# A change to a kernel

A Trainium2 kernel in raw Bass. Each change is traced through the code before it is run; then its result is given, and at the end why.

## The kernel

This version passes the check below.

~~~python
from contextlib import ExitStack
import numpy as np
import concourse.bass as bass
from concourse import mybir
F32 = mybir.dt.float32
I32 = mybir.dt.int32
ALU = mybir.AluOpType
ACT = mybir.ActivationFunctionType
P = 128
TABLES = 26
N = TABLES + 1
B = 2048
TILE_COUNT = B // P
GROUP = 256
GROUPS = B // GROUP
TILES = GROUP // P
SLOTS = 2 * TILES
HALF = N // 2
UNITS = HALF + 1
CHUNKS = -(-UNITS // 4)
H1, H2 = 512, 256
H1_CHUNKS, H2_CHUNKS = H1 // P, H2 // P
BLOCK = 4
BLOCK_COLS = BLOCK * N
TILE_BLOCKS = P // BLOCK
GROUP_BLOCKS = GROUP // BLOCK
BANK_BLOCKS = 512 // BLOCK_COLS
ROUND_BLOCKS = 2 * BANK_BLOCKS
TILE_ROUNDS = TILE_BLOCKS // ROUND_BLOCKS
ROUNDS = TILES * TILE_ROUNDS
PER_BANK = 4
TILE_BANKS = -(-N // PER_BANK)
TRANSPOSE_USES = TILES * TILE_BANKS
MLP_USES = H1_CHUNKS + H2_CHUNKS + 1
WIDE = 32
def dlrm_tower(nc, dense, ids, tables, w1_dense, w1_again, w1_units, b1, w2, b2, w3, identity, late_rows, y):
    ctx = ExitStack()
    with ctx:
        def sb(name, shape, dtype):
            return ctx.enter_context(nc.sbuf_tensor(name, shape, dtype))
        def ps(name, shape):
            return ctx.enter_context(nc.psum_tensor(name, shape, F32))
        def sem(name):
            return ctx.enter_context(nc.semaphore(name))
        identity_sb = sb("identity_sb", [P, P], F32)
        late_sb = sb("late_sb", [P, HALF], I32)
        w1d_sb = sb("w1d_sb", [P, H1], F32)
        w1a_sb = sb("w1a_sb", [P, H1], F32)
        w1u_sb = sb("w1u_sb", [P, CHUNKS, H1], F32)
        w2_sb = sb("w2_sb", [P, H1_CHUNKS, H2], F32)
        w3_sb = sb("w3_sb", [P, H2_CHUNKS], F32)
        b1_sb = sb("b1_sb", [P, H1_CHUNKS], F32)
        b2_sb = sb("b2_sb", [P, H2_CHUNKS], F32)
        ids_sb = sb("ids_sb", [P, SLOTS, TABLES], I32)
        rows = sb("rows", [P, SLOTS, N, P], F32)
        embed_t = sb("embed_t", [P, SLOTS, P, WIDE], F32)
        units = sb("units", [P, UNITS, GROUP_BLOCKS], F32)
        packed = sb("packed", [P, CHUNKS, BLOCK, GROUP_BLOCKS], F32)
        hidden1 = sb("hidden1", [P, H1_CHUNKS, GROUP], F32)
        hidden2 = sb("hidden2", [P, H2_CHUNKS, GROUP], F32)
        y_sb = sb("y_sb", [1, B], F32)
        transpose_ps = ps("transpose_ps", [P, 2, PER_BANK, P])
        gram_ps = ps("gram_ps", [P, 4, 512])
        mlp_ps = ps("mlp_ps", [P, 2, 512])
        weights_loaded = sem("weights_loaded")
        const_loaded = sem("const_loaded")
        ids_loaded = [sem(f"ids_loaded{i}") for i in range(SLOTS)]
        gathered = [sem(f"gathered{i}") for i in range(SLOTS)]
        dense_loaded = [sem(f"dense_loaded{i}") for i in range(SLOTS)]
        padding_zeroed = sem("padding_zeroed")
        w1_summed = sem("w1_summed")
        gathers_begun = sem("gathers_begun")
        rounds_begun = sem("rounds_begun")
        transposed = sem("transposed")
        embed_even = sem("embed_even")
        embed_odd = sem("embed_odd")
        gram_ready = sem("gram_ready")
        late_copied = sem("late_copied")
        early_copied = sem("early_copied")
        units_packed = sem("units_packed")
        mlp_ready = sem("mlp_ready")
        mlp_copied = sem("mlp_copied")
        y_stored = sem("y_stored")
        PACK_DMAS = 16
        GATHERS = 16 * TABLES
        def features(u):
            return range(PER_BANK * u, min(N, PER_BANK * (u + 1)))
        def gram_slot(i):
            b = 2 * (i % 2)
            return gram_ps[:, b:b + 2, 0:BANK_BLOCKS * BLOCK_COLS].rearrange("p a (q s m) -> p a q s m", s=BLOCK, m=N)
        def unit_slot(s, r, first, last):
            at = units[32 * s:32 * s + 32, first:last, r * ROUND_BLOCKS:(r + 1) * ROUND_BLOCKS]
            return at.rearrange("p k (a q) -> p a q k", a=2)
        block = ctx.enter_context(nc.Block())
        @block.sync
        def _(sp):
            def load_tile(i, slot, first):
                t = SLOTS * i + slot
                if not first:
                    sp.wait_ge(gathered[slot], GATHERS * i)
                    sp.wait_ge(transposed, TILE_BANKS * (SLOTS * (i - 1) + slot + 1))
                sp.dma_start(ids_sb[:, slot, :], ids[bass.ds(t * P, P), :]).then_inc(ids_loaded[slot], 16)
                sp.dma_start(rows[:, slot, 0, :], dense[bass.ds(t * P, P), :]).then_inc(dense_loaded[slot], 16)
            def pack(g):
                sp.wait_ge(early_copied, ROUNDS * (g + 1))
                for s in range(BLOCK):
                    for j in range(4):
                        some = len(range(j, UNITS, 4))
                        sp.dma_start(packed[32 * j:32 * j + 32, 0:some, s, :],
                                     units[32 * s:32 * s + 32, j:UNITS:4, :]).then_inc(units_packed, 16)
            for slot in range(SLOTS):
                load_tile(0, slot, True)
            sp.dma_start(identity_sb[:, :], identity).then_inc(const_loaded, 16)
            sp.dma_start(late_sb[:, :], late_rows).then_inc(const_loaded, 16)
            sp.dma_start(w1d_sb[:, :], w1_dense).then_inc(weights_loaded, 16)
            sp.dma_start(w1a_sb[:, :], w1_again).then_inc(weights_loaded, 16)
            sp.dma_start(w1u_sb[:, 0:CHUNKS - 1, :],
                         w1_units[0:(CHUNKS - 1) * P, :].rearrange("(c p) h -> p c h", p=P)).then_inc(weights_loaded, 16)
            sp.dma_start(w1u_sb[0:64, CHUNKS - 1, :], w1_units[(CHUNKS - 1) * P:, :]).then_inc(weights_loaded, 16)
            sp.dma_start(b1_sb[:, :], b1).then_inc(weights_loaded, 16)
            sp.dma_start(w2_sb[:, :, :], w2.rearrange("(c p) h -> p c h", p=P)).then_inc(weights_loaded, 16)
            sp.dma_start(b2_sb[:, :], b2).then_inc(weights_loaded, 16)
            sp.dma_start(w3_sb[:, :], w3).then_inc(weights_loaded, 16)
            with sp.Fori(0, GROUPS // 2 - 1) as i:
                for half in range(2):
                    for slot in range(half * TILES, (half + 1) * TILES):
                        load_tile(i + 1, slot, False)
                    pack(2 * i + half)
            pack(GROUPS - 2)
            pack(GROUPS - 1)
            sp.wait_ge(mlp_copied, MLP_USES * GROUPS + 1)
            sp.dma_start(y.rearrange("(a b) c -> a (b c)", a=1), y_sb[0:1, :]).then_inc(y_stored, 16)
            sp.wait_ge(y_stored, 16)
        @block.gpsimd
        def _(pool):
            def gather(i, slot):
                pool.wait_ge(ids_loaded[slot], 16 * (i + 1))
                pool.sem_inc(gathers_begun, 1)
                for f in range(TABLES):
                    nc.gpsimd.indirect_dma_start(
                        rows[:, slot, 1 + f, :], None, tables[f],
                        bass.IndirectOffsetOnAxis(ids_sb[:, slot, f:f + 1], 0)).then_inc(gathered[slot], 16)
            with pool.Fori(0, TILE_COUNT // SLOTS) as i:
                for slot in range(SLOTS):
                    gather(i, slot)
        def copy_transposes(copy, t2, u, buf):
            f = features(u)
            bank = (t2 * TILE_BANKS + u) % 2
            out = embed_t[:, buf * TILES + t2, :, f[0]:f[-1] + 1].rearrange("p b n -> p n b")
            return copy(out, transpose_ps[:, bank, 0:len(f), :])
        @block.scalar
        def _(act):
            def embed_copies(g, buf):
                for v in range(TRANSPOSE_USES // 2):
                    use = 2 * v
                    act.wait_ge(transposed, TRANSPOSE_USES * g + use + 1)
                    copy_transposes(nc.scalar.copy, use // TILE_BANKS, use % TILE_BANKS, buf).then_inc(embed_even, 1)
            def mlp_copies(g):
                for m in range(MLP_USES):
                    act.wait_ge(mlp_ready, MLP_USES * g + m + 1)
                    src = mlp_ps[:, m % 2, 0:GROUP]
                    if m < H1_CHUNKS:
                        nc.scalar.activation(hidden1[:, m, :], src, ACT.Relu, bias=b1_sb[:, m:m + 1]).then_inc(mlp_copied, 1)
                    elif m < H1_CHUNKS + H2_CHUNKS:
                        c = m - H1_CHUNKS
                        nc.scalar.activation(hidden2[:, c, :], src, ACT.Relu, bias=b2_sb[:, c:c + 1]).then_inc(mlp_copied, 1)
                    else:
                        out = y_sb[0:1, bass.ds(g * GROUP, GROUP)].rearrange("p (q s) -> p s q", s=BLOCK)
                        nc.scalar.copy(out, src[0:1, :].rearrange("p (s q) -> p s q", s=BLOCK)).then_inc(mlp_copied, 1)
            def late_columns(g):
                for r in range(ROUNDS):
                    act.wait_ge(gram_ready, ROUNDS * g + r + 1)
                    for s in range(BLOCK):
                        last = nc.scalar.copy(unit_slot(s, r, 0, UNITS),
                                              gram_slot(r)[32 * s:32 * s + 32, :, :, s, HALF:N])
                    last.then_inc(late_copied, 1)
            act.sem_inc(mlp_copied, 1)
            act.wait_ge(weights_loaded, 16 * 8)
            embed_copies(0, 0)
            late_columns(0)
            with act.Fori(0, GROUPS // 2 - 1) as i:
                for half in range(2):
                    g = 2 * i + 1 + half
                    embed_copies(g, 1 - half)
                    mlp_copies(g - 1)
                    late_columns(g)
            embed_copies(GROUPS - 1, 1)
            mlp_copies(GROUPS - 2)
            late_columns(GROUPS - 1)
            mlp_copies(GROUPS - 1)
        @block.vector
        def _(dve):
            def embed_copies(g, buf):
                for v in range(TRANSPOSE_USES // 2):
                    use = 2 * v + 1
                    dve.wait_ge(transposed, TRANSPOSE_USES * g + use + 1)
                    copy_transposes(nc.vector.tensor_copy, use // TILE_BANKS, use % TILE_BANKS, buf).then_inc(embed_odd, 1)
            def early_columns(g):
                for r in range(ROUNDS):
                    dve.wait_ge(late_copied, ROUNDS * g + r + 1)
                    dve.sem_inc(rounds_begun, 1)
                    for s in range(BLOCK):
                        rows_taken = late_sb[32 * s:32 * s + 32, None, None, :].to_broadcast([32, 2, BANK_BLOCKS, HALF])
                        last = nc.vector.copy_predicated(unit_slot(s, r, 1, UNITS), rows_taken,
                                                         gram_slot(r)[32 * s:32 * s + 32, :, :, s, 0:HALF])
                    last.then_inc(early_copied, 1)
            dve.wait_ge(const_loaded, 32)
            for slot in range(SLOTS):
                last = nc.vector.memset(embed_t[:, slot, :, N:WIDE], 0.0)
            last.then_inc(padding_zeroed, 1)
            embed_copies(0, 0)
            dve.wait_ge(weights_loaded, 16 * 8)
            nc.vector.tensor_tensor(w1d_sb[:, :], w1d_sb[:, :], w1a_sb[:, :], ALU.add).then_inc(w1_summed, 1)
            early_columns(0)
            with dve.Fori(0, GROUPS // 2 - 1) as i:
                for half in range(2):
                    g = 2 * i + 1 + half
                    embed_copies(g, 1 - half)
                    early_columns(g)
            embed_copies(GROUPS - 1, 1)
            early_columns(GROUPS - 1)
        @block.tensor
        def _(pe):
            def transposes(pair, buf, first):
                g = 2 * pair + buf
                for t2 in range(TILES):
                    slot = buf * TILES + t2
                    pe.wait_ge(dense_loaded[slot], 16 * (pair + 1))
                    pe.wait_ge(gathered[slot], GATHERS * (pair + 1))
                    for u in range(TILE_BANKS):
                        use = t2 * TILE_BANKS + u
                        if not (first and use < 2):
                            pe.wait_ge((embed_even, embed_odd)[use % 2], TRANSPOSE_USES // 2 * g + use // 2)
                        for i, f in enumerate(features(u)):
                            last = nc.tensor.transpose(transpose_ps[:, use % 2, i, :], rows[:, slot, f, :], identity_sb[:, :])
                        last.then_inc(transposed, 1)
            def grams(g, buf, first):
                for r in range(ROUNDS):
                    if r % TILE_ROUNDS == 0:
                        done = (r // TILE_ROUNDS + 1) * TILE_BANKS
                        pe.wait_ge(embed_even, TRANSPOSE_USES // 2 * g + (done + 1) // 2)
                        pe.wait_ge(embed_odd, TRANSPOSE_USES // 2 * g + done // 2)
                    if not (first and r < 2):
                        pe.wait_ge(early_copied, ROUNDS * g + r - 1)
                    slot = buf * TILES + r // TILE_ROUNDS
                    for i in range(ROUND_BLOCKS):
                        b = (r % TILE_ROUNDS) * ROUND_BLOCKS + i
                        at = (i % BANK_BLOCKS) * BLOCK_COLS
                        last = nc.tensor.matmul(gram_ps[:, 2 * (r % 2) + i // BANK_BLOCKS, at:at + BLOCK_COLS],
                                                embed_t[:, slot, b * BLOCK:(b + 1) * BLOCK, :],
                                                embed_t[:, slot, b * BLOCK:(b + 1) * BLOCK, 0:N],
                                                start=True, stop=True)
                    last.then_inc(gram_ready, 1)
            def dense_columns(buf):
                whole = embed_t[:, buf * TILES:(buf + 1) * TILES, :, 0]
                return whole.rearrange("p t (q s) -> p s t q", s=BLOCK)
            def mlp(g, buf):
                pe.wait_ge(units_packed, 16 * PACK_DMAS * (g + 1))
                for m in range(MLP_USES):
                    out = mlp_ps[:, m % 2, 0:GROUP]
                    need = {H1_CHUNKS: H1_CHUNKS, H1_CHUNKS + H2_CHUNKS: H1_CHUNKS + H2_CHUNKS}.get(m, max(m - 1, 0))
                    pe.wait_ge(mlp_copied, MLP_USES * g + need + 1)
                    if m < H1_CHUNKS:
                        h = slice(m * P, (m + 1) * P)
                        for c in range(CHUNKS):
                            k = P if c < CHUNKS - 1 else 64
                            nc.tensor.matmul(out, w1u_sb[0:k, c, h], packed[0:k, c, :, :], start=(c == 0), stop=False)
                        last = nc.tensor.matmul(out, w1d_sb[:, h], dense_columns(buf), start=False, stop=True)
                    elif m < H1_CHUNKS + H2_CHUNKS:
                        h = slice((m - H1_CHUNKS) * P, (m - H1_CHUNKS + 1) * P)
                        for c in range(H1_CHUNKS):
                            last = nc.tensor.matmul(out, w2_sb[:, c, h], hidden1[:, c, :], start=(c == 0), stop=(c == H1_CHUNKS - 1))
                    else:
                        for c in range(H2_CHUNKS):
                            last = nc.tensor.matmul(out[0:1, :], w3_sb[:, c:c + 1], hidden2[:, c, :],
                                                    start=(c == 0), stop=(c == H2_CHUNKS - 1))
                    last.then_inc(mlp_ready, 1)
            pe.wait_ge(const_loaded, 32)
            transposes(0, 0, True)
            pe.wait_ge(padding_zeroed, 1)
            grams(0, 0, True)
            pe.wait_ge(w1_summed, 1)
            pe.wait_ge(weights_loaded, 16 * 8)
            with pe.Fori(0, GROUPS // 2 - 1) as i:
                for half in range(2):
                    g, buf = 2 * i + 1 + half, 1 - half
                    transposes(i + half, buf, False)
                    mlp(g - 1, 1 - buf)
                    grams(g, buf, False)
            transposes(GROUPS // 2 - 1, 1, False)
            mlp(GROUPS - 2, 0)
            grams(GROUPS - 1, 1, False)
            mlp(GROUPS - 1, 1)
def unit_rows():
    def pair(i, j):
        i, j = min(i, j), max(i, j)
        return P + i * N - i * (i + 1) // 2 + (j - i - 1)
    seen, rows = set(), -np.ones((UNITS, 32), int)
    for k in range(UNITS):
        for n in range(N):
            m = k - 1 if k and k <= n < k + HALF else HALF + k
            if n != m and pair(n, m) not in seen:
                seen.add(pair(n, m))
                rows[k, n] = pair(n, m)
    assert len(seen) == N * (N - 1) // 2
    return rows.reshape(-1)
def by_partition(x):
    return np.ascontiguousarray(x.reshape(-1, P).T)
def kernel(**inputs):
    import concourse.bacc as bacc
    from concourse.bass_utils import run_bass_kernel_spmd
    a = {name: np.asarray(x) for name, x in inputs.items()}
    pairs = P + N * (N - 1) // 2
    w1 = a["W_top1"]
    where = unit_rows()
    w1_units = np.zeros((UNITS * 32, H1), w1.dtype)
    w1_units[where >= 0] = w1[where[where >= 0]]
    late = np.zeros((BLOCK, 32, HALF), np.int32)
    for k in range(1, UNITS):
        late[:, k:k + HALF, k - 1] = 1
    given = {
        "dense": a["r_dense_features"], "ids": a["ids"],
        **{f"table{f}": a[f"tbl_{f}"] for f in range(TABLES)},
        "w1_dense": np.ascontiguousarray(w1[0:P]), "w1_again": np.ascontiguousarray(w1[pairs:]), "w1_units": w1_units,
        "b1": by_partition(a["b_top1"]), "w2": a["W_top2"], "b2": by_partition(a["b_top2"]), "w3": by_partition(a["W_top3"]),
        "identity": np.eye(P, dtype=np.float32), "late_rows": late.reshape(P, HALF),
    }
    nc = bacc.Bacc("TRN2", target_bir_lowering=False, num_devices=1)
    aps = {n: nc.dram_tensor(n, x.shape, mybir.dt.from_np(x.dtype), kind="ExternalInput").ap() for n, x in given.items()}
    y = nc.dram_tensor("y", (B, 1), F32, kind="ExternalOutput").ap()
    tables = [aps.pop(f"table{f}") for f in range(TABLES)]
    dlrm_tower(nc, tables=tables, y=y, **aps)
    result = run_bass_kernel_spmd(nc, [given], core_ids=[0])
    return result.results[0]["y"]
~~~

## The check

Each version is built for the chip and then run in the instruction-level simulator with its race detector on. The run must end, and the outputs must be finite and agree with the reference within bounds. A version can fail by a data race, a semaphore race, a deadlock, NaN or inf, wrong values, a read of memory that it has not written, or a refusal by the build. The simulator fills memory that was never written with NaN and refuses most reads of bytes that still belong to an earlier tile.

## Change 1, to the kernel above

~~~diff
--- before.py
+++ after.py
@@ -3,6 +3,7 @@
 import concourse.bass as bass
 from concourse import mybir
 F32 = mybir.dt.float32
+F32R = mybir.dt.float32r
 I32 = mybir.dt.int32
 ALU = mybir.AluOpType
 ACT = mybir.ActivationFunctionType
@@ -10,6 +11,17 @@
 TABLES = 26
 N = TABLES + 1
 B = 2048
+HOT_ROWS = 1000
+HOT = 7
+ROWS = [1000, 125000, 12500, 1250, 12500, 1000, 1250, 1000, 1000, 1000, 12500, 1000, 1250, 1250, 1250, 1000, 1000,
+        12500, 1250, 1250, 1000, 1000, 1250, 1000, 1250, 12500]
+HOT_TABLES = [f for f in range(TABLES) if ROWS[f] == HOT_ROWS][:HOT]
+GATHERED_TABLES = [f for f in range(TABLES) if f not in HOT_TABLES]
+GATHERED = len(GATHERED_TABLES)
+FEATURES = [0] + [1 + f for f in GATHERED_TABLES + HOT_TABLES]
+HOT_FEATURE = 1 + GATHERED
+HOT_P = 125
+HOT_STEPS = HOT_ROWS // HOT_P
 TILE_COUNT = B // P
 GROUP = 256
 GROUPS = B // GROUP
@@ -25,15 +37,16 @@
 TILE_BLOCKS = P // BLOCK
 GROUP_BLOCKS = GROUP // BLOCK
 BANK_BLOCKS = 512 // BLOCK_COLS
-ROUND_BLOCKS = 2 * BANK_BLOCKS
+ROUND_BLOCKS = BANK_BLOCKS
 TILE_ROUNDS = TILE_BLOCKS // ROUND_BLOCKS
 ROUNDS = TILES * TILE_ROUNDS
 PER_BANK = 4
-TILE_BANKS = -(-N // PER_BANK)
+TILE_BANKS = -(-HOT_FEATURE // PER_BANK)
 TRANSPOSE_USES = TILES * TILE_BANKS
+HOT_AFTER = [[7 - 2 * i for i in reversed(range(HOT // 2))], [7 - 2 * i for i in reversed(range(HOT - HOT // 2))]]
 MLP_USES = H1_CHUNKS + H2_CHUNKS + 1
 WIDE = 32
-def dlrm_tower(nc, dense, ids, tables, w1_dense, w1_again, w1_units, b1, w2, b2, w3, identity, late_rows, y):
+def dlrm_tower(nc, dense, ids, hot_ids, row_numbers, tables, w1_dense, w1_again, w1_units, b1, w2, b2, w3, identity, late_rows, y):
     ctx = ExitStack()
     with ctx:
         def sb(name, shape, dtype):
@@ -45,28 +58,48 @@
         identity_sb = sb("identity_sb", [P, P], F32)
         late_sb = sb("late_sb", [P, HALF], I32)
         w1d_sb = sb("w1d_sb", [P, H1], F32)
-        w1a_sb = sb("w1a_sb", [P, H1], F32)
         w1u_sb = sb("w1u_sb", [P, CHUNKS, H1], F32)
         w2_sb = sb("w2_sb", [P, H1_CHUNKS, H2], F32)
         w3_sb = sb("w3_sb", [P, H2_CHUNKS], F32)
         b1_sb = sb("b1_sb", [P, H1_CHUNKS], F32)
         b2_sb = sb("b2_sb", [P, H2_CHUNKS], F32)
         ids_sb = sb("ids_sb", [P, SLOTS, TABLES], I32)
-        rows = sb("rows", [P, SLOTS, N, P], F32)
+        rows = sb("rows", [P, TILES, HOT_FEATURE, P], F32)
+        hot_ids_sb = sb("hot_ids_sb", [P, B], F32R)
+        selector = sb("selector", [P, HOT, HOT_P], F32R)
+        row_numbers_sb = sb("row_numbers_sb", [HOT_P, HOT_STEPS], F32)
+        table_hi = sb("table_hi", [HOT_P, HOT, HOT_STEPS, P], F32R)
+        table_lo = sb("table_lo", [HOT_P, HOT, HOT_STEPS, P], F32R)
+        one_hot = sb("one_hot", [HOT_P, 2, HOT_STEPS, GROUP], F32R)
         embed_t = sb("embed_t", [P, SLOTS, P, WIDE], F32)
-        units = sb("units", [P, UNITS, GROUP_BLOCKS], F32)
+        units = sb("units", [P, 2, UNITS, GROUP_BLOCKS], F32)
         packed = sb("packed", [P, CHUNKS, BLOCK, GROUP_BLOCKS], F32)
         hidden1 = sb("hidden1", [P, H1_CHUNKS, GROUP], F32)
         hidden2 = sb("hidden2", [P, H2_CHUNKS, GROUP], F32)
         y_sb = sb("y_sb", [1, B], F32)
+        raw_tables = [packed[0:HOT_P].rearrange("p c s q -> p (c s q)").rearrange("p (j d) -> p j d", d=P),
+                      hidden1[0:HOT_P].rearrange("p c b -> p (c b)").rearrange("p (j d) -> p j d", d=P)]
+        w1a_sb = hidden2[:, :, :].rearrange("p c b -> p (c b)")
         transpose_ps = ps("transpose_ps", [P, 2, PER_BANK, P])
-        gram_ps = ps("gram_ps", [P, 4, 512])
+        gram_ps = ps("gram_ps", [P, 2, 512])
+        hot_ids_ps = ps("hot_ids_ps", [P, 512])
+        hot_ps = ps("hot_ps", [P, 512])
         mlp_ps = ps("mlp_ps", [P, 2, 512])
         weights_loaded = sem("weights_loaded")
         const_loaded = sem("const_loaded")
         ids_loaded = [sem(f"ids_loaded{i}") for i in range(SLOTS)]
-        gathered = [sem(f"gathered{i}") for i in range(SLOTS)]
-        dense_loaded = [sem(f"dense_loaded{i}") for i in range(SLOTS)]
+        gathered = [[sem(f"gathered{i}_{u}") for u in range(TILE_BANKS)] for i in range(TILES)]
+        dense_loaded = [sem(f"dense_loaded{i}") for i in range(TILES)]
+        raw_loaded = [sem(f"raw_loaded{i}") for i in range(2)]
+        hi_split = sem("hi_split")
+        lo_split = sem("lo_split")
+        hot_ids_zeroed = sem("hot_ids_zeroed")
+        hot_ids_loaded = sem("hot_ids_loaded")
+        selector_ready = sem("selector_ready")
+        hot_ids_ready = sem("hot_ids_ready")
+        one_hot_ready = sem("one_hot_ready")
+        hot_ready = sem("hot_ready")
+        hot_copied = sem("hot_copied")
         padding_zeroed = sem("padding_zeroed")
         w1_summed = sem("w1_summed")
         gathers_begun = sem("gathers_begun")
@@ -82,38 +115,48 @@
         mlp_copied = sem("mlp_copied")
         y_stored = sem("y_stored")
         PACK_DMAS = 16
-        GATHERS = 16 * TABLES
         def features(u):
-            return range(PER_BANK * u, min(N, PER_BANK * (u + 1)))
+            return range(PER_BANK * u, min(HOT_FEATURE, PER_BANK * (u + 1)))
+        def gathers(u):
+            return [f for f in features(u) if f > 0]
         def gram_slot(i):
-            b = 2 * (i % 2)
-            return gram_ps[:, b:b + 2, 0:BANK_BLOCKS * BLOCK_COLS].rearrange("p a (q s m) -> p a q s m", s=BLOCK, m=N)
-        def unit_slot(s, r, first, last):
-            at = units[32 * s:32 * s + 32, first:last, r * ROUND_BLOCKS:(r + 1) * ROUND_BLOCKS]
-            return at.rearrange("p k (a q) -> p a q k", a=2)
+            return gram_ps[:, i % 2, 0:BANK_BLOCKS * BLOCK_COLS].rearrange("p (q s m) -> p q s m", s=BLOCK, m=N)
+        def unit_slot(buf, s, r, first, last):
+            at = units[32 * s:32 * s + 32, buf, first:last, r * ROUND_BLOCKS:(r + 1) * ROUND_BLOCKS]
+            return at.rearrange("p k q -> p q k")
         block = ctx.enter_context(nc.Block())
         @block.sync
         def _(sp):
-            def load_tile(i, slot, first):
-                t = SLOTS * i + slot
-                if not first:
-                    sp.wait_ge(gathered[slot], GATHERS * i)
-                    sp.wait_ge(transposed, TILE_BANKS * (SLOTS * (i - 1) + slot + 1))
+            def load_ids(t, slot):
                 sp.dma_start(ids_sb[:, slot, :], ids[bass.ds(t * P, P), :]).then_inc(ids_loaded[slot], 16)
-                sp.dma_start(rows[:, slot, 0, :], dense[bass.ds(t * P, P), :]).then_inc(dense_loaded[slot], 16)
-            def pack(g):
+            def load_dense(t, t2):
+                sp.dma_start(rows[:, t2, 0, :], dense[bass.ds(t * P, P), :]).then_inc(dense_loaded[t2], 16)
+            def load_hot_table(k):
+                if k >= 2:
+                    sp.wait_ge(lo_split, k - 1)
+                sp.dma_start(raw_tables[k % 2], tables[HOT_TABLES[k]].rearrange("(p j) d -> p j d", p=HOT_P)).then_inc(
+                    raw_loaded[k % 2], 16)
+            def pack(g, buf):
                 sp.wait_ge(early_copied, ROUNDS * (g + 1))
                 for s in range(BLOCK):
                     for j in range(4):
                         some = len(range(j, UNITS, 4))
                         sp.dma_start(packed[32 * j:32 * j + 32, 0:some, s, :],
-                                     units[32 * s:32 * s + 32, j:UNITS:4, :]).then_inc(units_packed, 16)
-            for slot in range(SLOTS):
-                load_tile(0, slot, True)
+                                     units[32 * s:32 * s + 32, buf, j:UNITS:4, :]).then_inc(units_packed, 16)
+            load_ids(0, 0)
             sp.dma_start(identity_sb[:, :], identity).then_inc(const_loaded, 16)
+            sp.dma_start(row_numbers_sb[:, :], row_numbers).then_inc(const_loaded, 16)
+            load_hot_table(0)
+            load_hot_table(1)
+            for slot in range(1, SLOTS):
+                load_ids(slot, slot)
+            for t2 in range(TILES):
+                load_dense(t2, t2)
             sp.dma_start(late_sb[:, :], late_rows).then_inc(const_loaded, 16)
+            for k in range(2, HOT):
+                load_hot_table(k)
             sp.dma_start(w1d_sb[:, :], w1_dense).then_inc(weights_loaded, 16)
-            sp.dma_start(w1a_sb[:, :], w1_again).then_inc(weights_loaded, 16)
+            sp.dma_start(w1a_sb, w1_again).then_inc(weights_loaded, 16)
             sp.dma_start(w1u_sb[:, 0:CHUNKS - 1, :],
                          w1_units[0:(CHUNKS - 1) * P, :].rearrange("(c p) h -> p c h", p=P)).then_inc(weights_loaded, 16)
             sp.dma_start(w1u_sb[0:64, CHUNKS - 1, :], w1_units[(CHUNKS - 1) * P:, :]).then_inc(weights_loaded, 16)
@@ -123,26 +166,42 @@
             sp.dma_start(w3_sb[:, :], w3).then_inc(weights_loaded, 16)
             with sp.Fori(0, GROUPS // 2 - 1) as i:
                 for half in range(2):
-                    for slot in range(half * TILES, (half + 1) * TILES):
-                        load_tile(i + 1, slot, False)
-                    pack(2 * i + half)
-            pack(GROUPS - 2)
-            pack(GROUPS - 1)
+                    g = 2 * i + half
+                    for t2 in range(TILES):
+                        sp.wait_ge(transposed, TRANSPOSE_USES * g + TILE_BANKS * (t2 + 1))
+                        load_dense(TILES * (g + 1) + t2, t2)
+                        load_ids(TILES * (g + 2) + t2, half * TILES + t2)
+                    pack(g, half)
+            for t2 in range(TILES):
+                sp.wait_ge(transposed, TRANSPOSE_USES * (GROUPS - 2) + TILE_BANKS * (t2 + 1))
+                load_dense(TILES * (GROUPS - 1) + t2, t2)
+            pack(GROUPS - 2, 0)
+            pack(GROUPS - 1, 1)
             sp.wait_ge(mlp_copied, MLP_USES * GROUPS + 1)
             sp.dma_start(y.rearrange("(a b) c -> a (b c)", a=1), y_sb[0:1, :]).then_inc(y_stored, 16)
             sp.wait_ge(y_stored, 16)
         @block.gpsimd
         def _(pool):
-            def gather(i, slot):
+            def gather(i, slot, first):
+                t2 = slot % TILES
                 pool.wait_ge(ids_loaded[slot], 16 * (i + 1))
-                pool.sem_inc(gathers_begun, 1)
-                for f in range(TABLES):
-                    nc.gpsimd.indirect_dma_start(
-                        rows[:, slot, 1 + f, :], None, tables[f],
-                        bass.IndirectOffsetOnAxis(ids_sb[:, slot, f:f + 1], 0)).then_inc(gathered[slot], 16)
-            with pool.Fori(0, TILE_COUNT // SLOTS) as i:
+                for u in range(TILE_BANKS):
+                    if not first:
+                        pool.wait_ge(transposed, TILE_BANKS * (SLOTS * i + slot - TILES) + u + 1)
+                        pool.sem_inc(gathers_begun, 1)
+                    for f in gathers(u):
+                        table = GATHERED_TABLES[f - 1]
+                        nc.gpsimd.indirect_dma_start(
+                            rows[:, t2, f, :], None, tables[table],
+                            bass.IndirectOffsetOnAxis(ids_sb[:, slot, table:table + 1], 0)).then_inc(gathered[t2][u], 16)
+            gather(0, 0, True)
+            pool.wait_ge(hot_ids_zeroed, 1)
+            nc.gpsimd.dma_start(hot_ids_sb[0:HOT, :], hot_ids).then_inc(hot_ids_loaded, 16)
+            for slot in range(1, SLOTS):
+                gather(0, slot, slot < TILES)
+            with pool.Fori(1, TILE_COUNT // SLOTS) as i:
                 for slot in range(SLOTS):
-                    gather(i, slot)
+                    gather(i, slot, False)
         def copy_transposes(copy, t2, u, buf):
             f = features(u)
             bank = (t2 * TILE_BANKS + u) % 2
@@ -150,9 +209,10 @@
             return copy(out, transpose_ps[:, bank, 0:len(f), :])
         @block.scalar
         def _(act):
-            def embed_copies(g, buf):
-                for v in range(TRANSPOSE_USES // 2):
-                    use = 2 * v
+            def embed_copies(g, buf, t2):
+                for use in range(t2 * TILE_BANKS, (t2 + 1) * TILE_BANKS):
+                    if use % 2:
+                        continue
                     act.wait_ge(transposed, TRANSPOSE_USES * g + use + 1)
                     copy_transposes(nc.scalar.copy, use // TILE_BANKS, use % TILE_BANKS, buf).then_inc(embed_even, 1)
             def mlp_copies(g):
@@ -167,90 +227,142 @@
                     else:
                         out = y_sb[0:1, bass.ds(g * GROUP, GROUP)].rearrange("p (q s) -> p s q", s=BLOCK)
                         nc.scalar.copy(out, src[0:1, :].rearrange("p (s q) -> p s q", s=BLOCK)).then_inc(mlp_copied, 1)
-            def late_columns(g):
-                for r in range(ROUNDS):
-                    act.wait_ge(gram_ready, ROUNDS * g + r + 1)
-                    for s in range(BLOCK):
-                        last = nc.scalar.copy(unit_slot(s, r, 0, UNITS),
-                                              gram_slot(r)[32 * s:32 * s + 32, :, :, s, HALF:N])
-                    last.then_inc(late_copied, 1)
+            def late_columns(g, buf, r):
+                act.wait_ge(gram_ready, ROUNDS * g + r + 1)
+                for s in range(BLOCK):
+                    last = nc.scalar.copy(unit_slot(buf, s, r, 0, UNITS), gram_slot(r)[32 * s:32 * s + 32, :, s, HALF:N])
+                last.then_inc(late_copied, 1)
+            def hot_copy(g, k, buf):
+                act.wait_ge(hot_ready, HOT * g + k + 1)
+                out = embed_t[:, buf * TILES:(buf + 1) * TILES, :, HOT_FEATURE + k]
+                nc.scalar.copy(out, hot_ps[:, 0:GROUP].rearrange("p (t b) -> p t b", t=TILES)).then_inc(hot_copied, 1)
+            def group(g, buf, mlp_before, hot_next):
+                hot = iter(range(HOT))
+                for t2 in range(TILES):
+                    embed_copies(g, buf, t2)
+                    for r in range(TILE_ROUNDS):
+                        late_columns(g, buf, t2 * TILE_ROUNDS + r)
+                        if hot_next and r in HOT_AFTER[t2]:
+                            hot_copy(g + 1, next(hot), 1 - buf)
+                    if mlp_before and t2 == 0:
+                        mlp_copies(g - 1)
             act.sem_inc(mlp_copied, 1)
+            for k in range(HOT):
+                act.wait_ge(raw_loaded[k % 2], 16 * (k // 2 + 1))
+                nc.scalar.copy(table_hi[:, k], raw_tables[k % 2]).then_inc(hi_split, 1)
+                hot_copy(0, k, 0)
+            group(0, 0, False, True)
             act.wait_ge(weights_loaded, 16 * 8)
-            embed_copies(0, 0)
-            late_columns(0)
             with act.Fori(0, GROUPS // 2 - 1) as i:
                 for half in range(2):
-                    g = 2 * i + 1 + half
-                    embed_copies(g, 1 - half)
-                    mlp_copies(g - 1)
-                    late_columns(g)
-            embed_copies(GROUPS - 1, 1)
-            mlp_copies(GROUPS - 2)
-            late_columns(GROUPS - 1)
+                    group(2 * i + 1 + half, 1 - half, True, True)
+            group(GROUPS - 1, 1, True, False)
             mlp_copies(GROUPS - 1)
         @block.vector
         def _(dve):
-            def embed_copies(g, buf):
-                for v in range(TRANSPOSE_USES // 2):
-                    use = 2 * v + 1
+            def embed_copies(g, buf, t2):
+                for use in range(t2 * TILE_BANKS, (t2 + 1) * TILE_BANKS):
+                    if use % 2 == 0:
+                        continue
                     dve.wait_ge(transposed, TRANSPOSE_USES * g + use + 1)
                     copy_transposes(nc.vector.tensor_copy, use // TILE_BANKS, use % TILE_BANKS, buf).then_inc(embed_odd, 1)
-            def early_columns(g):
-                for r in range(ROUNDS):
-                    dve.wait_ge(late_copied, ROUNDS * g + r + 1)
-                    dve.sem_inc(rounds_begun, 1)
-                    for s in range(BLOCK):
-                        rows_taken = late_sb[32 * s:32 * s + 32, None, None, :].to_broadcast([32, 2, BANK_BLOCKS, HALF])
-                        last = nc.vector.copy_predicated(unit_slot(s, r, 1, UNITS), rows_taken,
-                                                         gram_slot(r)[32 * s:32 * s + 32, :, :, s, 0:HALF])
-                    last.then_inc(early_copied, 1)
-            dve.wait_ge(const_loaded, 32)
+            def early_columns(g, buf, r):
+                dve.wait_ge(late_copied, ROUNDS * g + r + 1)
+                dve.sem_inc(rounds_begun, 1)
+                for s in range(BLOCK):
+                    rows_taken = late_sb[32 * s:32 * s + 32, None, :].to_broadcast([32, BANK_BLOCKS, HALF])
+                    last = nc.vector.copy_predicated(unit_slot(buf, s, r, 1, UNITS), rows_taken,
+                                                     gram_slot(r)[32 * s:32 * s + 32, :, s, 0:HALF])
+                last.then_inc(early_copied, 1)
+            def make_one_hot(g, k, buf, first):
+                i = HOT * g + k
+                if not first:
+                    dve.wait_ge(hot_ready, i - 1)
+                dve.wait_ge(hot_ids_ready, i + 1)
+                ids_over = hot_ids_ps[0:HOT_P, None, 0:GROUP].to_broadcast([HOT_P, HOT_STEPS, GROUP])
+                numbers_over = row_numbers_sb[:, :, None].to_broadcast([HOT_P, HOT_STEPS, GROUP])
+                nc.vector.tensor_tensor(one_hot[:, (HOT * buf + k) % 2], ids_over, numbers_over, ALU.is_equal).then_inc(
+                    one_hot_ready, 1)
+            def group(g, buf, hot_next):
+                hot = iter(range(1, HOT))
+                for t2 in range(TILES):
+                    embed_copies(g, buf, t2)
+                    if hot_next and t2 == 0:
+                        make_one_hot(g + 1, 0, 1 - buf, False)
+                    for r in range(TILE_ROUNDS):
+                        early_columns(g, buf, t2 * TILE_ROUNDS + r)
+                        if hot_next and r in HOT_AFTER[t2]:
+                            for k in [k for k in [next(hot, HOT)] if k < HOT]:
+                                make_one_hot(g + 1, k, 1 - buf, False)
+            nc.vector.memset(hot_ids_sb[:, :].bitcast(F32), 0.0).then_inc(hot_ids_zeroed, 1)
+            dve.wait_ge(const_loaded, 16 * 3)
+            nc.vector.tensor_copy(selector[:, :, :], identity_sb[:, 0:HOT, None].to_broadcast([P, HOT, HOT_P])).then_inc(
+                selector_ready, 1)
             for slot in range(SLOTS):
                 last = nc.vector.memset(embed_t[:, slot, :, N:WIDE], 0.0)
             last.then_inc(padding_zeroed, 1)
-            embed_copies(0, 0)
+            make_one_hot(0, 0, 0, True)
+            for k in range(HOT):
+                dve.wait_ge(hi_split, k + 1)
+                nc.vector.tensor_tensor(table_lo[:, k], raw_tables[k % 2], table_hi[:, k].bitcast(F32),
+                                        ALU.subtract).then_inc(lo_split, 1)
+                if k + 1 < HOT:
+                    make_one_hot(0, k + 1, 0, k == 0)
+            group(0, 0, True)
             dve.wait_ge(weights_loaded, 16 * 8)
-            nc.vector.tensor_tensor(w1d_sb[:, :], w1d_sb[:, :], w1a_sb[:, :], ALU.add).then_inc(w1_summed, 1)
-            early_columns(0)
+            nc.vector.tensor_tensor(w1d_sb[:, :], w1d_sb[:, :], w1a_sb, ALU.add).then_inc(w1_summed, 1)
             with dve.Fori(0, GROUPS // 2 - 1) as i:
-                for half in range(2):
-                    g = 2 * i + 1 + half
-                    embed_copies(g, 1 - half)
-                    early_columns(g)
-            embed_copies(GROUPS - 1, 1)
-            early_columns(GROUPS - 1)
+                group(2 * i + 1, 1, True)
+                group(2 * i + 2, 0, True)
+            group(GROUPS - 1, 1, False)
         @block.tensor
         def _(pe):
-            def transposes(pair, buf, first):
-                g = 2 * pair + buf
-                for t2 in range(TILES):
-                    slot = buf * TILES + t2
-                    pe.wait_ge(dense_loaded[slot], 16 * (pair + 1))
-                    pe.wait_ge(gathered[slot], GATHERS * (pair + 1))
-                    for u in range(TILE_BANKS):
-                        use = t2 * TILE_BANKS + u
-                        if not (first and use < 2):
-                            pe.wait_ge((embed_even, embed_odd)[use % 2], TRANSPOSE_USES // 2 * g + use // 2)
-                        for i, f in enumerate(features(u)):
-                            last = nc.tensor.transpose(transpose_ps[:, use % 2, i, :], rows[:, slot, f, :], identity_sb[:, :])
-                        last.then_inc(transposed, 1)
-            def grams(g, buf, first):
-                for r in range(ROUNDS):
+            def transposes(g, t2, first):
+                pe.wait_ge(dense_loaded[t2], 16 * (g + 1))
+                for u in range(TILE_BANKS):
+                    use = t2 * TILE_BANKS + u
+                    pe.wait_ge(gathered[t2][u], 16 * len(gathers(u)) * (g + 1))
+                    if not (first and use < 2):
+                        pe.wait_ge((embed_even, embed_odd)[use % 2], TRANSPOSE_USES // 2 * g + use // 2)
+                    for i, f in enumerate(features(u)):
+                        last = nc.tensor.transpose(transpose_ps[:, use % 2, i, :], rows[:, t2, f, :], identity_sb[:, :])
+                    last.then_inc(transposed, 1)
+            def broadcast_ids(g, k):
+                nc.tensor.matmul(hot_ids_ps[0:HOT_P, 0:GROUP], selector[:, k, :], hot_ids_sb[:, bass.ds(g * GROUP, GROUP)],
+                                 start=True, stop=True).then_inc(hot_ids_ready, 1)
+            def look_up(g, k, buf, first=False):
+                i = HOT * g + k
+                pe.wait_ge(one_hot_ready, i + 1)
+                if k + 1 < HOT:
+                    broadcast_ids(g, k + 1)
+                if not first:
+                    pe.wait_ge(hot_copied, i)
+                parts = [(table, j) for j in range(HOT_STEPS) for table in (table_hi, table_lo)]
+                for table, j in parts:
+                    last = nc.tensor.matmul(hot_ps[:, 0:GROUP], table[:, k, j, :], one_hot[:, (HOT * buf + k) % 2, j, :],
+                                            start=(j == 0 and table is table_hi),
+                                            stop=(j == HOT_STEPS - 1 and table is table_lo))
+                last.then_inc(hot_ready, 1)
+            def grams(g, t2, buf, first, hot):
+                for r in range(t2 * TILE_ROUNDS, (t2 + 1) * TILE_ROUNDS):
                     if r % TILE_ROUNDS == 0:
-                        done = (r // TILE_ROUNDS + 1) * TILE_BANKS
+                        done = (t2 + 1) * TILE_BANKS
                         pe.wait_ge(embed_even, TRANSPOSE_USES // 2 * g + (done + 1) // 2)
                         pe.wait_ge(embed_odd, TRANSPOSE_USES // 2 * g + done // 2)
+                        pe.wait_ge(hot_copied, HOT * (g + 1))
                     if not (first and r < 2):
                         pe.wait_ge(early_copied, ROUNDS * g + r - 1)
-                    slot = buf * TILES + r // TILE_ROUNDS
+                    slot = buf * TILES + t2
                     for i in range(ROUND_BLOCKS):
                         b = (r % TILE_ROUNDS) * ROUND_BLOCKS + i
-                        at = (i % BANK_BLOCKS) * BLOCK_COLS
-                        last = nc.tensor.matmul(gram_ps[:, 2 * (r % 2) + i // BANK_BLOCKS, at:at + BLOCK_COLS],
+                        at = i * BLOCK_COLS
+                        last = nc.tensor.matmul(gram_ps[:, r % 2, at:at + BLOCK_COLS],
                                                 embed_t[:, slot, b * BLOCK:(b + 1) * BLOCK, :],
                                                 embed_t[:, slot, b * BLOCK:(b + 1) * BLOCK, 0:N],
                                                 start=True, stop=True)
                     last.then_inc(gram_ready, 1)
+                    if hot and r % TILE_ROUNDS in HOT_AFTER[t2]:
+                        look_up(g + 1, next(hot), 1 - buf)
             def dense_columns(buf):
                 whole = embed_t[:, buf * TILES:(buf + 1) * TILES, :, 0]
                 return whole.rearrange("p t (q s) -> p s t q", s=BLOCK)
@@ -275,21 +387,30 @@
                             last = nc.tensor.matmul(out[0:1, :], w3_sb[:, c:c + 1], hidden2[:, c, :],
                                                     start=(c == 0), stop=(c == H2_CHUNKS - 1))
                     last.then_inc(mlp_ready, 1)
-            pe.wait_ge(const_loaded, 32)
-            transposes(0, 0, True)
+            def group(g, buf, first, mlp_before, hot_next):
+                hot = iter(range(HOT)) if hot_next else None
+                for t2 in range(TILES):
+                    transposes(g, t2, first)
+                    if hot_next and t2 == 0:
+                        broadcast_ids(g + 1, 0)
+                    grams(g, t2, buf, first, hot)
+                    if mlp_before and t2 == 0:
+                        mlp(g - 1, 1 - buf)
+            pe.wait_ge(const_loaded, 16 * 3)
+            pe.wait_ge(selector_ready, 1)
+            pe.wait_ge(hot_ids_loaded, 16)
+            broadcast_ids(0, 0)
+            for k in range(HOT):
+                pe.wait_ge(lo_split, k + 1)
+                look_up(0, k, 0, first=(k == 0))
             pe.wait_ge(padding_zeroed, 1)
-            grams(0, 0, True)
+            group(0, 0, True, False, True)
             pe.wait_ge(w1_summed, 1)
             pe.wait_ge(weights_loaded, 16 * 8)
             with pe.Fori(0, GROUPS // 2 - 1) as i:
                 for half in range(2):
-                    g, buf = 2 * i + 1 + half, 1 - half
-                    transposes(i + half, buf, False)
-                    mlp(g - 1, 1 - buf)
-                    grams(g, buf, False)
-            transposes(GROUPS // 2 - 1, 1, False)
-            mlp(GROUPS - 2, 0)
-            grams(GROUPS - 1, 1, False)
+                    group(2 * i + 1 + half, 1 - half, False, True, True)
+            group(GROUPS - 1, 1, False, True, False)
             mlp(GROUPS - 1, 1)
 def unit_rows():
     def pair(i, j):
@@ -299,9 +420,10 @@
     for k in range(UNITS):
         for n in range(N):
             m = k - 1 if k and k <= n < k + HALF else HALF + k
-            if n != m and pair(n, m) not in seen:
-                seen.add(pair(n, m))
-                rows[k, n] = pair(n, m)
+            row = pair(FEATURES[n], FEATURES[m]) if n != m else -1
+            if row not in seen | {-1}:
+                seen.add(row)
+                rows[k, n] = row
     assert len(seen) == N * (N - 1) // 2
     return rows.reshape(-1)
 def by_partition(x):
@@ -319,7 +441,8 @@
     for k in range(1, UNITS):
         late[:, k:k + HALF, k - 1] = 1
     given = {
-        "dense": a["r_dense_features"], "ids": a["ids"],
+        "dense": a["r_dense_features"], "ids": a["ids"], "hot_ids": np.ascontiguousarray(a["ids"].T[HOT_TABLES]),
+        "row_numbers": np.arange(HOT_ROWS, dtype=np.float32).reshape(HOT_P, HOT_STEPS),
         **{f"table{f}": a[f"tbl_{f}"] for f in range(TABLES)},
         "w1_dense": np.ascontiguousarray(w1[0:P]), "w1_again": np.ascontiguousarray(w1[pairs:]), "w1_units": w1_units,
         "b1": by_partition(a["b_top1"]), "w2": a["W_top2"], "b2": by_partition(a["b_top2"]), "w3": by_partition(a["W_top3"]),
~~~

### Trace

1. The diff in order.
- Constants: `HOT_TABLES`, `FEATURES`, `HOT_P = 125`. `ROUND_BLOCKS` becomes 4, `TILE_ROUNDS` 8, `ROUNDS` 16, `TILE_BANKS` 5, `TRANSPOSE_USES` 10.
- Buffers: `rows` shrinks to two tiles of 20 features. F32R tensors are added, `units` is doubled, `raw_tables` aliases `packed` and `hidden1`, `w1a_sb` aliases `hidden2`. `gram_ps` becomes two banks, and `hot_ids_ps` and `hot_ps` are new.
- Semaphores: `gathered` per tile and bank, plus `raw_loaded`, splits, one-hot and hot ones.
- SP: ids, dense and hot tables load separately; `pack` takes a buffer.
- Pool: gathers per bank, and one casting DMA of `hot_ids`.
- ACT, DVE, PE: `group` interleaves hot lookups with grams; MLP runs between tiles.
- Host: `unit_rows` permuted through `FEATURES`; two new inputs.

2. SBUF bytes per partition. Identity, late, w1d, w1u, w2, w3, b1, b2 and ids: 512+52+2048+8192+4096+8+16+8+416 = 15348. `rows` 20480 gives 35828; `hot_ids_sb` 8192 gives 44020; `selector` 3500 and row numbers 32 give 47552; the two tables 57344 give 104896; `one_hot` 16384 gives 121280; `embed_t` 65536 gives 186816; `units` 7168 gives 193984; packed, hidden1, hidden2 10240 give 204224; `y_sb` 8192 gives 212416. The Trainium skill's SBUF page leaves about 208 KiB, about 212,800 bytes. The margin is about 400, or about 300 if each tensor is padded to 32 bytes. It fits, tightly; small builder constants could matter. PSUM: 2+2+1+1+2 = 8 banks, exactly full.

3. Aliases. `packed` has 4*4*64 = 1024 floats, `hidden1` 4*256 = 1024, each equal to 8*128. `load_hot_table(k)` waits `lo_split >= k - 1`, so table k-2 has been subtracted, and that DVE op had waited `hi_split`, so the ACT read is finished too. Does `pack(0)` overwrite a raw table? It waits `early_copied >= 16`, later on DVE than all seven subtractions. ACT writes `hidden1` and `hidden2` only after `mlp_ready`, behind PE's `lo_split` and `w1_summed` waits. Closed.

4. Prologue deadlock question. The three `const_loaded` DMAs are all issued before `load_hot_table(2)` blocks, so the waits for 48 can pass. DVE makes one-hot 0 after `broadcast_ids(0, 0)`; ACT splits table 0; DVE subtracts it and waits `hot_ids_ready >= 2`. PE has passed `lo_split >= 1` and `one_hot_ready >= 1` and broadcasts 1. At k=1 DVE wants `hot_ready >= 1` for one-hot 2, which lookup 0 gives. ACT copies hot 0 after it, then splits table 1. Lookup k wants `hot_copied >= k`. No cycle. Pool issues `hot_ids` after the first gather, whose ids load is SP's first DMA.

5. Gathers. Tile t waits `transposed >= 5*(t - 2) + u + 1`: slot 2, i=0 wants u+1; slot 3 wants 5+u+1; tile 15 wants 65+u+1. That releases exactly bank u of the same `rows` half. PE waits `gathered[t2][u] >= 16*len*(g+1)`, with 3 gathers for u=0 and 4 otherwise; the next round on that semaphore starts only after the transposes which followed that wait, so partial increments of two rounds never mix.
Dense reload waits `10*g + 5*(t2+1)`. Ids for tile 2(g+2)+t2 go to slot half*2+t2 after all gathers of the previous holder completed. Loop g=0..5 loads ids through tile 15, and the tail loads dense tiles 14 and 15.

6. Transposes. Ten uses split 5 even and 5 odd. Tile 0 has even 0, 2, 4 and odd 1, 3; tile 1 the rest. `grams` waits 3 and 2, then 5 and 5, above 5g. ACT and DVE filters `use % 2` give the same sequence. Correct.

7. Steady interleave. `HOT_AFTER` is [3,5,7] and [1,3,5,7], 7 lookups. In group g DVE makes one-hot 0 before round 0, then one after each listed round; the seventh slot yields `HOT` and is skipped. At r=3 PE takes lookup 0, broadcasts 1, and ACT copies after late round 3. DVE's one-hot 1 waits `hot_ready >= 7(g+1)`, already true. At r=5 lookup 1 wants one-hot 1, made after early round 3, and `hot_copied >= 7(g+1)+1`, made after late round 3; `early_copied >= 16g+4` precedes it on DVE. After r=7 PE does lookup 2 then `mlp(g - 1)`, and ACT does hot copy 2 then `mlp_copies(g - 1)`. The second tile proceeds alike, ending with lookup 6 at r=15. No cycle.

8. Buffer reuse. `one_hot` index (7*buf+k)%2 follows parity of 7g+k, and `hot_ready >= i - 1` covers lookup i-2. `hot_ids_ps` is overwritten after `one_hot_ready` of its reader; the group's first broadcast follows lookup 6's wait in PE order. `hot_ps` is guarded by `hot_copied`. Gram bank r%2 is guarded by `early_copied >= 16g + r - 1`, and DVE reads each bank only after ACT's `late_copied`, so there is no bank collision.

9. Can hot copies for g+1 race with `mlp(g - 1)`, both on `embed_t` buffer 1-buf? ACT writes column 20+k while PE reads only `embed_t[..., 0]`. Bytes are disjoint. The grams of g-1 precede the lookup on PE, where matmuls complete in program order. The padding memset is columns 27 to 31, also disjoint. Embed copies for g+1 wait for transposes issued after `mlp(g - 1)`.

10. `units` and `packed`. Late columns of g+2 need grams behind `mlp(g)`, which waited for pack g. `pack(g + 1)` needs early rounds 8 to 15 of g+1, whose grams follow `mlp(g)`. Both close.

11. Values. Row 8p+j matches `reshape(HOT_P, HOT_STEPS)` and `"(p j) d"`. Ids up to 999 survive reduced mantissas. The selector picks partition k; the other partitions are zeroed. Hi plus lo restores nearly full precision. `unit_rows` renames through `FEATURES`, and dense stays feature 0. Unit column r*4+i equals tile*32+b, matching `dense_columns`. `ROWS` rests on the reference, not printed; seven entries of 1000 are chosen.

12. Legality. The int32 to F32R cast is on Pool's DMA, which the Trainium skill's DMA page assigns to SWDGE. DVE `is_equal` has one PSUM input. Lookups are K=125, N=256, within one bank. The memset through `bitcast(F32)` feeds an F32R matmul, and the selector has 125 columns; the Trainium skill states no rule on either. Zero is exact in any rounding. A builder check there remains possible.

13. Weighing. Nothing found is certain to fail. The riskiest new access is the hot copy into the buffer the MLP still reads, closed by `whole = embed_t[:, buf * TILES:(buf + 1) * TILES, :, 0]`. Remaining risk is a refusal over F32R producers or the about 300 bytes of space. The forecast is a pass.

Verdict before the run: it passes the check (chance of passing: 80 in 100).

### Result

The version passed the check.

## Why change 1 passed

A near version failed with a data race:

~~~text
RaceCondition: Single-core race (core 0)
WRITE(units) without proper synchronization with prior op READ(units) that updates units_packed to 16, but this WRITE only waited on units_packed >= 0. The prior op is SDMA packets on HWDGE queue of SP (qSPDynamicHW) engines 0,1,2,3,4,5,6,7,8,9,10,11,12,13,14,15 (#28 on engine 0).
Prior Instruction I-139 :  SP DMACopy wait:S[early_copied]>=R[SP_tmp_136] out=[dt.float32@packed_set:[[1024, 32], [256, 4], [1, 64]]] in=[dt.float32@units_set:[[896, 32], [256, 4], [1, 64]]] queue=qSPDynamicHW mode=Copy oob_is_err=True cce_op=AluOpType.bypass single_packet=False ant_dge_precooked=False  update:S[units_packed]+=16
[cut]
~~~

From that version to this one (the hunks that bear on the fault; 4 others are left out):

~~~diff
--- before.py
+++ after.py
@@ -74,5 +73,5 @@
         one_hot = sb("one_hot", [HOT_P, 2, HOT_STEPS, GROUP], F32R)
         embed_t = sb("embed_t", [P, SLOTS, P, WIDE], F32)
-        units = sb("units", [P, UNITS, GROUP_BLOCKS], F32)
+        units = sb("units", [P, 2, UNITS, GROUP_BLOCKS], F32)
         packed = sb("packed", [P, CHUNKS, BLOCK, GROUP_BLOCKS], F32)
         hidden1 = sb("hidden1", [P, H1_CHUNKS, GROUP], F32)
@@ -122,6 +122,6 @@
         def gram_slot(i):
             return gram_ps[:, i % 2, 0:BANK_BLOCKS * BLOCK_COLS].rearrange("p (q s m) -> p q s m", s=BLOCK, m=N)
-        def unit_slot(s, r, first, last):
-            at = units[32 * s:32 * s + 32, first:last, r * ROUND_BLOCKS:(r + 1) * ROUND_BLOCKS]
+        def unit_slot(buf, s, r, first, last):
+            at = units[32 * s:32 * s + 32, buf, first:last, r * ROUND_BLOCKS:(r + 1) * ROUND_BLOCKS]
             return at.rearrange("p k q -> p q k")
         block = ctx.enter_context(nc.Block())
@@ -137,5 +137,5 @@
                 sp.dma_start(raw_tables[k % 2], tables[HOT_TABLES[k]].rearrange("(p j) d -> p j d", p=HOT_P)).then_inc(
                     raw_loaded[k % 2], 16)
-            def pack(g):
+            def pack(g, buf):
                 sp.wait_ge(early_copied, ROUNDS * (g + 1))
                 for s in range(BLOCK):
@@ -143,5 +143,5 @@
                         some = len(range(j, UNITS, 4))
                         sp.dma_start(packed[32 * j:32 * j + 32, 0:some, s, :],
-                                     units[32 * s:32 * s + 32, j:UNITS:4, :]).then_inc(units_packed, 16)
+                                     units[32 * s:32 * s + 32, buf, j:UNITS:4, :]).then_inc(units_packed, 16)
             load_ids(0, 0)
             sp.dma_start(identity_sb[:, :], identity).then_inc(const_loaded, 16)
@@ -172,10 +172,10 @@
                         load_dense(TILES * (g + 1) + t2, t2)
                         load_ids(TILES * (g + 2) + t2, half * TILES + t2)
-                    pack(g)
+                    pack(g, half)
             for t2 in range(TILES):
                 sp.wait_ge(transposed, TRANSPOSE_USES * (GROUPS - 2) + TILE_BANKS * (t2 + 1))
                 load_dense(TILES * (GROUPS - 1) + t2, t2)
-            pack(GROUPS - 2)
-            pack(GROUPS - 1)
+            pack(GROUPS - 2, 0)
+            pack(GROUPS - 1, 1)
             sp.wait_ge(mlp_copied, MLP_USES * GROUPS + 1)
             sp.dma_start(y.rearrange("(a b) c -> a (b c)", a=1), y_sb[0:1, :]).then_inc(y_stored, 16)
@@ -228,8 +228,8 @@
                         out = y_sb[0:1, bass.ds(g * GROUP, GROUP)].rearrange("p (q s) -> p s q", s=BLOCK)
                         nc.scalar.copy(out, src[0:1, :].rearrange("p (s q) -> p s q", s=BLOCK)).then_inc(mlp_copied, 1)
-            def late_columns(g, r):
+            def late_columns(g, buf, r):
                 act.wait_ge(gram_ready, ROUNDS * g + r + 1)
                 for s in range(BLOCK):
-                    last = nc.scalar.copy(unit_slot(s, r, 0, UNITS), gram_slot(r)[32 * s:32 * s + 32, :, s, HALF:N])
+                    last = nc.scalar.copy(unit_slot(buf, s, r, 0, UNITS), gram_slot(r)[32 * s:32 * s + 32, :, s, HALF:N])
                 last.then_inc(late_copied, 1)
             def hot_copy(g, k, buf):
@@ -242,5 +242,5 @@
                     embed_copies(g, buf, t2)
                     for r in range(TILE_ROUNDS):
-                        late_columns(g, t2 * TILE_ROUNDS + r)
+                        late_columns(g, buf, t2 * TILE_ROUNDS + r)
                         if hot_next and r in HOT_AFTER[t2]:
                             hot_copy(g + 1, next(hot), 1 - buf)
@@ -267,10 +267,10 @@
                     dve.wait_ge(transposed, TRANSPOSE_USES * g + use + 1)
                     copy_transposes(nc.vector.tensor_copy, use // TILE_BANKS, use % TILE_BANKS, buf).then_inc(embed_odd, 1)
-            def early_columns(g, r):
+            def early_columns(g, buf, r):
                 dve.wait_ge(late_copied, ROUNDS * g + r + 1)
                 dve.sem_inc(rounds_begun, 1)
                 for s in range(BLOCK):
                     rows_taken = late_sb[32 * s:32 * s + 32, None, :].to_broadcast([32, BANK_BLOCKS, HALF])
-                    last = nc.vector.copy_predicated(unit_slot(s, r, 1, UNITS), rows_taken,
+                    last = nc.vector.copy_predicated(unit_slot(buf, s, r, 1, UNITS), rows_taken,
                                                      gram_slot(r)[32 * s:32 * s + 32, :, s, 0:HALF])
                 last.then_inc(early_copied, 1)
@@ -291,5 +291,5 @@
                         make_one_hot(g + 1, 0, 1 - buf, False)
                     for r in range(TILE_ROUNDS):
-                        early_columns(g, t2 * TILE_ROUNDS + r)
+                        early_columns(g, buf, t2 * TILE_ROUNDS + r)
                         if hot_next and r in HOT_AFTER[t2]:
                             for k in [k for k in [next(hot, HOT)] if k < HOT]:
~~~

The fragile place is `units`. In the kernel before the change, `mlp(g - 1, 1 - buf)` ran on PE before `grams(g, buf, False)`. Its wait `pe.wait_ge(units_packed, 16 * PACK_DMAS * (g + 1))` therefore stood in front of every `gram_ready` of group g, and one `units` buffer was enough. Now the tile-0 grams of group g run before `mlp(g - 1, 1 - buf)`. ACT's `late_columns` can then write `units` while `pack` for group g-1 still reads it.

The near version had one buffer. Its message names a `units` write that knew only `units_packed >= 0`, against I-139, an SP DMA reading `units` under an `early_copied` wait. The writer is cut; it is likely the tile-0 `late_columns` copy of group 1.

The passing version writes `units[32 * s:32 * s + 32, buf, first:last, ...]`, so group g meets only `pack` of g-2. Before group g's grams, PE has run `mlp(g - 2)` inside group g-1, waiting for `units_packed` of 256*(g-1), all packs through g-2. That reaches ACT through `gram_ready`, and DVE through `late_copied`. The deciding rule comes from the message and the code: a compute write over bytes that an SP DMA reads needs a wait chain that shows the read complete, as here one that covers the DMA's full completion count. The DMA page agrees that only the full count means landed.

The trace in hindsight. The forecast was right. Step 10 decided it: "Late columns of g+2 need grams behind `mlp(g)`, which waited for pack g." It did not say that one buffer would race because tile-0 grams now precede `mlp(g - 1)`. The space sum recounts to 212416 bytes, about 400 below about 212,800. A separate `w1a_sb` of 2048 bytes would have exceeded that, so the alias pays for the second `units` buffer. The pass settles step 2's doubt about padding and step 12's about F32R producers for this build and simulator only; a chip run is not run. Step 11 took `ROWS` from the unprinted reference, and the pass bears it out.

To carry over. When part of a group's producing work is moved ahead of the step whose wait guarded a shared buffer, check which wait still covers the buffer's last DMA reader, and whether a second buffer moves that reader back to one that is covered.
